# A change to a kernel

A Trainium2 kernel in raw Bass. Each change is traced through the code before it is run; then its result is given, and at the end why.

## The inputs

The reference program's inputs, by name, type and shape:

~~~text
L0_attn_hidden_states: float32 [32, 256, 128]
L0_attn_Wq: float32 [128, 128]
L0_attn_bq: float32 [128]
L0_attn_Wk: float32 [128, 128]
L0_attn_bk: float32 [128]
L0_attn_Wv: float32 [128, 128]
L0_attn_bv: float32 [128]
L0_attn_rel_bias: float32 [32, 16]
L0_ffn_w_up: float32 [512, 128]
L0_ffn_w_down: float32 [128, 512]
L1_attn_w_attn: float32 [128, 384]
L1_attn_b_attn: float32 [384]
L1_attn_w_proj: float32 [128, 128]
L1_attn_b_proj: float32 [128]
L1_ffn_Wr: float32 [128, 8]
L1_ffn_W1: float32 [8, 128, 512]
L1_ffn_b1: float32 [8, 512]
L1_ffn_W2: float32 [8, 512, 128]
L1_ffn_b2: float32 [8, 128]
L2_attn_W_in: float32 [512, 128]
L2_attn_conv_w: float32 [256, 1, 4]
L2_attn_conv_b: float32 [256]
L2_attn_W_x: float32 [96, 256]
L2_attn_W_dt: float32 [256, 64]
L2_attn_b_dt: float32 [256]
L2_attn_log_A: float32 [256, 16]
L2_attn_D_param: float32 [256]
L2_attn_W_out: float32 [128, 256]
L2_attn_ln_w: float32 [128]
L2_attn_ln_b: float32 [128]
L2_ffn_router_weight: float32 [32, 128]
L2_ffn_e_score_bias: float32 [32]
L2_ffn_gate_up_proj: float32 [32, 128, 128]
L2_ffn_down_proj: float32 [32, 128, 64]
L2_ffn_shared_gate_w: float32 [128, 128]
L2_ffn_shared_up_w: float32 [128, 128]
L2_ffn_shared_down_w: float32 [128, 128]
L3_attn_Wz: float32 [128, 128]
L3_attn_bz: float32 [128]
L3_attn_Wh: float32 [128, 128]
L3_attn_bh: float32 [128]
L3_attn_swish_beta: float32 []
L3_attn_ln_gamma: float32 [128]
L3_attn_ln_beta: float32 [128]
L3_ffn_U1: float32 [128, 32]
L3_ffn_V1: float32 [32, 512]
L3_ffn_b1: float32 [512]
L3_ffn_U2: float32 [512, 32]
L3_ffn_V2: float32 [32, 128]
L3_ffn_b2: float32 [128]
~~~

## The kernel

This version passes the check below. Parts that the changes do not touch are left out, as marked.

~~~python
import math
from contextlib import ExitStack
import numpy as np
import concourse.bass as bass
from concourse import mybir
F32 = mybir.dt.float32
BF16 = mybir.dt.bfloat16
HOST_BF16 = mybir.dt.np(BF16)
ALU = mybir.AluOpType
ACT = mybir.ActivationFunctionType
AX = mybir.AxisListType
P = 128
B, S, D = 32, 256, 128
TILES = B * S // P
TB = S // P
H, DH = 16, 8
EPS = 1e-5
def wait(eng, sem, value):
    if not isinstance(value, int) or value > 0:
        eng.wait_ge(sem, value)
# ... lines 21 to 28 left out
    def sb(self, name, shape, dt=F32):
        return self.ctx.enter_context(self.nc.sbuf_tensor(f"{self.name}_{name}", shape, dt))
    def ps(self, name, shape, dt=F32):
        return self.ctx.enter_context(self.nc.psum_tensor(f"{self.name}_{name}", shape, dt))
# ... lines 33 to 39 left out
def norm_factors(nc, res, name, then=None):
    st, mean, rstd, rstd2 = res["stats"], res["mean"], res["rstd"], res["rstd2"]
    with ExitStack() as ctx:
        sc = Scope(nc, ctx, name)
        tmp, dif, var, nvar = (sc.sb(n, [P, TILES]) for n in ("tmp", "dif", "var", "nvar"))
        step, var_ready, root_ready = sc.sem("step"), sc.sem("var_ready"), sc.sem("root_ready")
# ... lines 46 to 79 left out
        def _(a):
            a.wait_ge(var_ready, 1)
            nc.scalar.activation(tmp[:], nvar[:], ACT.Sqrt).then_inc(root_ready, 1)
# ... lines 83 to 102 stand in the diff
GROUPS = TILES // G
def attention(nc, res, name, w, causal):
    x, mean, rstd, stats = res["x"], res["mean"], res["rstd"], res["stats"]
    scale = 1.0 / math.sqrt(DH)
    ROWS, MROW, KM = 3 * 3 * DH, 96, 96
    NPART, BUF, NP = 3, 4, 8
    BAND = 160
    K0Q, K1Q = S, (P if causal else S)
    with ExitStack() as ctx:
        sc = Scope(nc, ctx, name)
# ... lines 113 to 116 left out
        xn = [sc.sb(f"xn{i}", [P, TB, D]) for i in range(2)]
# ... lines 118 to 167 left out
        ident, identb = res["ident"], res["identb"]
# ... lines 169 to 246 left out
                def split(bb):
                    wait(act, s["qk_mm"], bb + 1)
                    wait(act, s["split_done"], bb)
                    wait(act, s["written"], 32 * bb)
                    nc.scalar.activation(qk32[:, 0:S], TURN[:, 0:S], ACT.Identity, bias=bqs[:], scale=scale)\
                        .then_inc(s["qk_ev"], 1)
                    nc.scalar.activation(qk32[:, S:2 * S], TURN[:, S:2 * S], ACT.Identity, bias=bqk[:, 1:2])\
                        .then_inc(s["qk_ev"], 1)
                    wait(act, s["qk_ev"], 2 * bb + 2)
                    nc.scalar.activation(parts[:, :, 0, :], qk32[:].rearrange("p (c q) -> p c q", c=2), ACT.Copy)\
                        .then_inc(s["first_part"], 1)
# ... lines 258 to 457 left out
                        wait(pe, s[sem], times * max(0, min(done, B)) + (1 if u == "R" else 0))
# ... lines 459 to 544 left out
        self.NPART, self.N = NPART, N = 3, 512
# ... lines 546 to 553 left out
        (self.loaded, self.made, self.got, self.seq, self.stored, self.placed, self.crows_stored) = (
            sc.sem("bias_" + n) for n in "loaded made got seq stored placed crows_stored".split())
# ... lines 556 to 560 left out
        NPART, N, lparts = self.NPART, self.N, self.lparts
# ... lines 562 to 578 left out
        N, line, lrest, lparts, seq = self.N, self.line, self.lrest, self.lparts, self.seq
# ... lines 580 to 597 left out
    bf = HOST_BF16
# ... lines 599 to 609 left out
    keep = np.tril(np.ones((P, P), bool))
# ... lines 611 to 614 left out
def normed(nc, v, res, out, g, rstd, inc):
    for t in range(G):
        nc.vector.tensor_scalar(out[:, t], res["x"][:, G * g + t], res["mean"][:, bass.ds(G * g + t, 1)],
                                rstd[:, bass.ds(G * g + t, 1)], ALU.subtract, ALU.mult).then_inc(inc, 1)
# ... lines 619 to 621 left out
def ternary_ffn(nc, res, name, w):
    x, ident = res["x"], res["ident"]
    C = 4
    norm_factors(nc, res, name + "n", then="rms")
    with ExitStack() as ctx:
        sc = Scope(nc, ctx, name)
# ... lines 628 to 630 left out
        xn = [sc.sb(f"xn{i}", [P, G, D]) for i in range(2)]
# ... lines 632 to 637 left out
        U = [sc.ps(f"U{i}", [P, GT]) for i in range(3)]
        OUT = [sc.ps(f"OUT{i}", [P, G, D]) for i in range(2)]
        SS = sc.ps("SS", [P, 512])
        xn_ready, xn_used, xt_ready, up_mm, gelu, sq_done, ss_mm, ms_ready, rms_ready, inv_ready, down_mm, added, half_ready, summed = (
            sc.sem(n) for n in "xn_ready xn_used xt_ready up_mm gelu sq_done ss_mm ms_ready rms_ready inv_ready down_mm added half_ready summed".split())
        block = ctx.enter_context(nc.Block())
        @block.vector
        def _(v):
            nc.vector.memset(half[:], 0.5).then_inc(half_ready, 1)
            def step(g, k, on):
# ... lines 648 to 661 left out
                if on(0):
                    wait(v, inv_ready, 2 * g + 2)
                    wait(v, down_mm, g + 1)
                    for t in range(G):
                        xs = x[:, G * g + t]
                        nc.vector.scalar_tensor_tensor(out=xs, in0=OUT[k][:, t], scalar=inv[:, t:t + 1], in1=xs,
# ... lines 668 to 674 stand in the diff
            def step(g, k, on):
                if on(1):
                    wait(q, summed, 2 * g)
                    for c in range(C):
                        h = hT[(k + 1) % 2][:, c]
                        wait(q, gelu, C * (g + 1) + c + 1)
                        nc.gpsimd.tensor_tensor(sq[(k + 1) % 2][:, c], h, h, ALU.mult).then_inc(sq_done, 1)
# ... lines 682 to 688 stand in the diff
                if on(2):
                    wait(act, xn_used, g + 3)
                    wait(act, up_mm, C * (g + 1))
                    nc.scalar.activation(xnT[k][:], T[:], ACT.Copy).then_inc(xt_ready, 1)
                if on(1):
                    wait(act, sq_done, C * g)
                    wait(act, down_mm, g)
                    for c in range(C):
                        n = C * (g + 1) + c
# ... lines 698 to 704 stand in the diff
                if on(2):
                    wait(pe, xn_ready, G * (g + 3))
# ... lines 707 to 717 left out
                if on(0):
# ... lines 719 to 725 left out
                    for t in range(G):
                        for c in range(C):
# ... lines 728 to 734 stand in the diff
        ab = tmp.sb("ab", [P, 512])
        total, thr = tmp.sb("total", [P, 2]), tmp.sb("thr", [P, 2, 2])
        above, below = tmp.sb("above", [P, 2, 512]), tmp.sb("below", [P, 2, 512])
        TT = tmp.ps("TT", [P, 512])
        loaded, summed, spread, seq = (tmp.sem(n) for n in "loaded summed spread seq".split())
        block = ctx.enter_context(nc.Block())
        both = (wu, wd)
# ... lines 742 to 778 left out
def lowrank_ffn(nc, res, name, w, out):
    x, ident = res["x"], res["ident"]
    C, R = 4, 32
    norm_factors(nc, res, name + "n")
    with ExitStack() as ctx:
        sc = Scope(nc, ctx, name)
# ... lines 785 to 790 left out
        xn = [sc.sb(f"xn{i}", [P, G, D]) for i in range(2)]
# ... lines 792 to 796 left out
        U = [sc.ps(f"U{i}", [P, GT]) for i in range(3)]
        OUT = sc.ps("OUT", [P, G, D])
        loaded, xn_ready, xn_used, xt_ready, p_mm, p_ready, up_mm, gelu, q_mm, q_ready, out_mm, added, stored = (
            sc.sem(n) for n in "loaded xn_ready xn_used xt_ready p_mm p_ready up_mm gelu q_mm q_ready out_mm added stored".split())
# ... lines 801 to 812 left out
        def _(v):
            def step(g, k, on):
# ... lines 815 to 818 left out
                if on(0):
                    wait(v, q_mm, g + 1)
                    wait(v, out_mm, g)
                    nc.vector.tensor_copy(qT[:], QQ[:]).then_inc(q_ready, 1)
                if on(3):
                    wait(v, xn_used, g + 2)
                    normed(nc, v, res, xn[(k + 1) % 2], g + 3, res["rstd"], xn_ready)
                if on(0):
# ... lines 827 to 833 stand in the diff
            def step(g, k, on):
                if on(2):
                    wait(act, xn_used, g + 3)
                    wait(act, p_mm, g + 2)
                    nc.scalar.activation(xnT[:], T[:], ACT.Copy).then_inc(xt_ready, 1)
                if on(1):
                    wait(act, q_mm, g)
                    for c in range(C):
                        n = C * (g + 1) + c
# ... lines 843 to 849 stand in the diff
            def step(g, k, on):
# ... lines 851 to 873 left out
                if on(0):
                    wait(pe, q_ready, g + 1)
                    wait(pe, added, g)
                    for t in range(G):
# ... lines 878 to 884 stand in the diff
    norm_factors(nc, res, name + "n")
    with ExitStack() as ctx:
        sc = Scope(nc, ctx, name)
# ... lines 888 to 891 left out
        xn = [sc.sb(f"xn{i}", [P, G, D]) for i in range(2)]
        xnT = sc.sb("xnT", [P, GT])
        keep, gate = ([sc.sb(f"{n}{i}", [P, GT]) for i in range(2)] for n in ("keep", "gate"))
# ... lines 895 to 901 left out
        Y = [sc.ps(f"Y{i}", [P, G, P]) for i in range(2)]
# ... lines 903 to 912 left out
        def _(act):
            act.wait_ge(nb, 2)
            def step(g, k, on):
                if on(2):
                    wait(act, xn_used, g + 3)
                    wait(act, h_mm, g + 2)
                    nc.scalar.activation(xnT[:], T[:], ACT.Copy).then_inc(xt_ready, 1)
                if on(1):
                    wait(act, seq, 3 * (g + 1) + 3)
                    nc.scalar.activation(sg[:], h[:], ACT.Sigmoid, scale=swish[:]).then_inc(swished, 1)
                if on(2):
                    wait(act, z_mm, g + 3)
# ... lines 925 to 931 stand in the diff
            def step(g, k, on):
                if on(0):
                    wait(q, ve_ready, g + 1)
                    nc.gpsimd.tensor_tensor(root[:], ve[:], power[:], ALU.pow).then_inc(root_ready, 1)
                    wait(q, yn_ready, G * (g + 1))
# ... lines 937 to 943 stand in the diff
            v.wait_ge(loaded, 16 * len(loads))
            nc.vector.tensor_scalar(nbz[:], bz[:], -1.0, None, ALU.mult).then_inc(nb, 1)
            v.wait_ge(nb, 2)
            def step(g, k, on):
# ... lines 948 to 976 left out
                if on(1):
                    wait(v, swished, g + 2)
                    wait(v, turned, g)
                    nc.vector.scalar_tensor_tensor(out=yT[(k + 1) % 2][:], in0=h[:], scalar=swish[:], in1=sg[:],
                                                   op0=ALU.mult, op1=ALU.mult).then_inc(y_ready, 1)
                if on(0):
                    wait(v, root_ready, g + 1)
                    wait(v, yg_ready, 2 * g)
# ... lines 985 to 991 stand in the diff
            def step(g, k, on):
                if on(2):
                    wait(pe, xn_ready, G * (g + 3))
# ... lines 995 to 1003 left out
                if on(1):
                    wait(pe, y_ready, g + 2)
                    wait(pe, yn_ready, G * g)
# ... lines 1007 to 1013 stand in the diff
    N = TILES * P
    K = 2 * N // E
    ROW = D + E
    A = K // P
# ... lines 1018 to 1024 left out
    with ExitStack() as outer:
# ... lines 1026 to 1036 left out
        router_scores(nc, res, so, name, w, wts, E, loads, keep=rows_v)
        choose(nc, res, name, w, wts, E, K, crow, span, rows_v)
        with ExitStack() as ctx:
            sc = Scope(nc, ctx, name + "e")
            NX, NY = 6, 3
# ... lines 1042 to 1228 left out
def by_group(eng, step, groups, items):
    def group(g, j, more):
# ... lines 1231 to 1249 stand in the diff
        kept = [sc.sem(f"kept{i}") for i in range(NX)]
        top, tot = sc.sb("top", [P, TILES]), sc.sb("tot", [P, TILES])
        T = [sc.ps(f"T{i}", [P, GT]) for i in range(2)]
        LG = [sc.ps(f"LG{i}", [P, 512]) for i in range(2)]
        loaded, xn_ready, xn_used, xt_ready, lg_mm, copied, seq, exped = (
            sc.sem(n) for n in "loaded xn_ready xn_used xt_ready lg_mm copied seq exped".split())
        block = ctx.enter_context(nc.Block())
        @block.sync
        def _(sp):
            sp.dma_start(wr[:], w["wr"]).then_inc(loaded, 16)
            loads(sp)
            if keep is not None:
# ... lines 1262 to 1264 left out
                for i in range(NX):
                    wait(sp, kept[i], 16 * (GROUPS // NX))
        @block.scalar
        def _(act):
            def step(g, k, on):
                if on(1):
# ... lines 1271 to 1277 stand in the diff
        def _(pe):
            pe.wait_ge(loaded, 16)
            def step(g, k, on):
                if on(1):
                    wait(pe, xn_ready, G * (g + 2))
                    wait(pe, xt_ready, g)
                    for t in range(G):
                        last = nc.tensor.transpose(T[(k + 1) % 2][:, t * P:t * P + P], xn[(k + 1) % 2 if keep is None else (g + 1) % NX][:, t], ident[:])
                    last.then_inc(xn_used, 1)
                if on(0):
                    wait(pe, xt_ready, g + 1)
                    wait(pe, copied, g - 1)
                    for t in range(G):
# ... lines 1291 to 1297 stand in the diff
                if on(2):
                    wait(v, xn_used, g + 1)
                    if keep is not None:
                        wait(v, kept[(g + 2) % NX], 16 * ((g + 2) // NX))
                    normed(nc, v, res, xn[k if keep is None else (g + 2) % NX], g + 2, res["rstd"], xn_ready)
                if on(0):
# ... lines 1304 to 1310 stand in the diff
            v.wait_ge(seq, 1)
            nc.vector.tensor_tensor(wts[:], wts[:], top[:].unsqueeze(2).to_broadcast(shape), ALU.subtract).then_inc(seq, 1)
# ... lines 1313 to 1322 left out
        sc = Scope(nc, ctx, name + "c")
        same, before = sc.sb("same", [P, P]), sc.sb("before", [P, P])
# ... lines 1325 to 1330 left out
        loaded, turned, seq, counted, total, off_mm, ranked, ended, spread, spanned, weighed = (
            sc.sem(n) for n in "loaded turned seq counted total off_mm ranked ended spread spanned weighed".split())
# ... lines 1333 to 1426 left out
    same = (r[:, None] % 8 == r[None, :] % 8)
    before = same & (r[:, None] < r[None, :])
# ... lines 1429 to 1431 left out
def routed_experts(nc, res, name, w):
    x, ident = res["x"], res["ident"]
    E, PAIRS, TOP = 32, 16, 6
# ... lines 1435 to 1437 left out
        sc = Scope(nc, ctx, name)
        wg, wu, wd = (sc.sb(n, [P, NQ, P]) for n in ("wg", "wu", "wd"))
        wr, bias, fresh = sc.sb("wr", [P, E]), sc.sb("bias", [P, G, E]), sc.sb("fresh", [P, G, E])
        sel = sc.sb("sel", [3 * E, PAIRS, P], BF16)
        zero = sc.sb("zero", [P, GT], BF16)
        xn = sc.sb("xn", [P, G, D])
# ... lines 1444 to 1552 left out
            def split(b, j):
                wait(pool, s["ct_read"], 2 * b + 2)
                wait(pool, s["down_mm"], b * NQ - NQ)
                lo, hi = slice(E, 2 * E), slice(2 * E, 3 * E)
                c1 = cb[j]
                nc.gpsimd.tensor_tensor(cr[hi], cf[hi], c1[hi], ALU.subtract).then_inc(s["cseq"], 1)
                nc.gpsimd.tensor_tensor(c2[hi], cf[hi], c1[hi], ALU.subtract).then_inc(s["cseq"], 1)
                wait(pool, s["cseq"], 2 * b + 2)
                nc.gpsimd.tensor_tensor(c1[hi], cr[hi], c2[hi], ALU.subtract).then_inc(s["c_ready"], 1)
                nc.gpsimd.tensor_tensor(c1[lo], cf[lo], c1[lo], ALU.subtract).then_inc(s["c_ready"], 1)
            split(0, 0)
            def step(g, j, q, more, nxt):
                if q == 12 and more:
                    split(g + 1, 1 - j)
# ... lines 1567 to 1591 left out
            def step(g, j, q, more, nxt):
                if more:
                    if q == 1:
                        evac(g + 1, 1 - j)
                    if q == 5:
                        exps(g + 1)
                    if q == 11:
                        weights(g + 1, 1 - j)
                if nxt:
                    silus(*nxt)
# ... lines 1602 to 1670 left out
def state_space(nc, res, name, w):
    x, ident = res["x"], res["ident"]
    NB, N, CH = GT // S, 16, 2
    norm_factors(nc, res, name + "n", then="norm")
    with ExitStack() as ctx:
        sc = Scope(nc, ctx, name)
        win, cw, wk = sc.sb("win", [P, 4, P]), sc.sb("cw", [P, 4, CH * P]), sc.sb("wk", [P, 4, CH * P])
        wdl, wbc, wdt, wout = (sc.sb(n, [P, CH, P]) for n in ("wdl", "wbc", "wdt", "wout"))
        cbias, bdt, dpar = (sc.sb(n, [P, CH]) for n in ("cbias", "bdt", "dpar"))
# ... lines 1680 to 1685 stand in the diff
        u = [sc.sb(f"u{i}", [P, CH, GT]) for i in range(2)]
        sz = [sc.sb(f"sz{i}", [P, CH, GT]) for i in range(2)]
        dtA = [sc.sb(f"dtA{i}", [P, CH, GT]) for i in range(2)]
        dtu = [sc.sb(f"dtu{i}", [P, CH, GT]) for i in range(2)]
        et = sc.sb("et", [P, CH, GT])
        dtl, bf, br = sc.sb("dtl", [P, GT]), sc.sb("bf", [P, GT]), sc.sb("br", [P, GT])
# ... lines 1692 to 1720 stand in the diff
                sp.dma_start(dst[:], w[n]).then_inc(s["loaded"], 16)
            def step(g, k, on):
                for n in range(N):
                    if on(1) and n == 9:
                        wait(sp, s["m_read"], U * (g + 1) + 5)
                        sp.dma_start(brows[(k + 1) % 2], bf[0:N, :]).then_inc(s["b_out"], 16)
                    if on(0) if n < N - 3 else on(1):
# ... lines 1728 to 1743 stand in the diff
                wait(pool, s["pseq"], 2 * b + 2)
# ... lines 1745 to 1823 stand in the diff
                    last = nc.vector.tensor_tensor(wk[:, t, c * P:c * P + P], win[:, c], cw[:, t, c * P:c * P + P], ALU.mult)
# ... lines 1825 to 1919 stand in the diff
                    if half:
# ... lines 1921 to 1943 stand in the diff
                    if on(0) and n < N - 1:
                        spread_C(g * N + (n + 1), n + 1, k)
                    if on(1) and n == N - 1:
                        wait(pe, s["bc_ready"], 2 * g + 4)
# ... lines 1948 to 1970 stand in the diff
        sel[r, r % 32] = 1.0
# ... lines 1972 to 1975 left out
    step = 8
    with ExitStack() as ctx:
        sc = Scope(nc, ctx, "load")
        loaded = [sc.sem(f"loaded{i}") for i in range(TILES // step)]
# ... lines 1980 to 1999 left out
        sc = Scope(nc, ctx, "g")
        res = {"x": sc.sb("x", [P, TILES, D]), "stats": sc.sb("stats", [P, TILES, 6]),
               "mean": sc.sb("mean", [P, TILES]), "rstd": sc.sb("rstd", [P, TILES]), "rstd2": sc.sb("rstd2", [P, TILES]),
               "ident": sc.sb("ident", [P, P]), "identb": sc.sb("identb", [P, P], BF16),
               "ones": sc.sb("ones", [P, P]),
               "ident_in": a["c_ident"], "identb_in": a["c_identb"], "out": out}
# ... lines 2006 to 2111 left out
~~~

## The check

Each version is built for the chip and then run in the instruction-level simulator with its race detector on. The run must end, and the outputs must be finite and agree with the reference within bounds. A version can fail by a data race, a semaphore race, a deadlock, NaN or inf, wrong values, a read of memory that it has not written, or a refusal by the build. The simulator fills memory that was never written with NaN and refuses most reads of bytes that still belong to an earlier tile.

## Change 1, to the kernel above

~~~diff
--- before.py
+++ after.py
@@ -83,20 +83,8 @@
             if then:
                 a.wait_ge(var_ready, 2)
                 nc.scalar.activation(tmp[:], var[:], ACT.Sqrt).then_inc(root_ready, 1)
-def pipeline(eng, step, n, lead, unroll=2, back=0, peel=1):
-    def static(g):
-        step(g, g % unroll, lambda off: 0 <= g + off < n)
-    start = peel + back + (n - lead - back - peel) % unroll
-    rounds = (n - lead - start) // unroll
-    for g in range(-lead, start):
-        static(g)
-    with eng.Fori(0, rounds) as i:
-        for k in range(unroll):
-            step(i * unroll + (start + k), (start + k) % unroll, lambda off: True)
-    for g in range(n - lead, n + back):
-        static(g)
-def straight(eng, step, n, lead):
-    for g in range(-lead, n):
+def straight(eng, step, n, lead, back=0):
+    for g in range(-lead, n + back):
         step(g, g % 2, lambda off: 0 <= g + off < n)
 G = 4
 GT = G * P
@@ -668,7 +656,7 @@
                                                        op0=ALU.mult, op1=ALU.add).then_inc(added, 1)
                     wait(v, added, G * (g + 1))
                     row_stats(nc, res, g)
-            pipeline(v, step, GROUPS, 3)
+            straight(v, step, GROUPS, 3)
         @block.gpsimd
         def _(q):
             q.wait_ge(half_ready, 1)
@@ -682,7 +670,7 @@
                 if on(0):
                     wait(q, ms_ready, g + 1)
                     nc.gpsimd.tensor_tensor(rms[:], ms[:], half[:], ALU.pow).then_inc(rms_ready, 1)
-            pipeline(q, step, GROUPS, 2)
+            straight(q, step, GROUPS, 2)
         @block.scalar
         def _(act):
             def step(g, k, on):
@@ -698,7 +686,7 @@
                         wait(act, up_mm, n + 1)
                         nc.scalar.activation(hT[(k + 1) % 2][:, c], U[(C * (k + 1) + c) % 2][:],
                                              ACT.Gelu).then_inc(gelu, 1)
-            pipeline(act, step, GROUPS, 2)
+            straight(act, step, GROUPS, 2)
         @block.tensor
         def _(pe):
             def step(g, k, on):
@@ -728,7 +716,7 @@
                             last = nc.tensor.matmul(OUT[k][:, t], hT[k][:, c, t * P:t * P + P], wd[:, c],
                                                     start=(c == 0), stop=(c == C - 1))
                     last.then_inc(down_mm, 1)
-            pipeline(pe, step, GROUPS, 2)
+            straight(pe, step, GROUPS, 2)
 def quantize(nc, res, name, w, wu, wd):
     with ExitStack() as ctx:
         tmp = Scope(nc, ctx, name + "q")
@@ -827,7 +815,7 @@
                     wait(v, out_mm, g + 1)
                     xs = x[:, bass.ds(G * g, G), :]
                     nc.vector.tensor_tensor(xs, xs, OUT[:], ALU.add).then_inc(added, 1)
-            pipeline(v, step, GROUPS, 3)
+            straight(v, step, GROUPS, 3)
         @block.scalar
         def _(act):
             act.wait_ge(loaded, 16 * len(loads))
@@ -843,7 +831,7 @@
                         wait(act, up_mm, n + 1)
                         nc.scalar.activation(hT[(k + 1) % 2][:, c], U[c % 2][:], ACT.Gelu_apprx_tanh,
                                              bias=b1[:, c:c + 1]).then_inc(gelu, 1)
-            pipeline(act, step, GROUPS, 2)
+            straight(act, step, GROUPS, 2)
         @block.tensor
         def _(pe):
             pe.wait_ge(loaded, 16 * len(loads))
@@ -878,7 +866,7 @@
                         nc.tensor.matmul(OUT[:, t], qT[:, t * P:t * P + P], v2[:], start=True, stop=False)
                         last = nc.tensor.matmul(OUT[:, t], res["ones"][0:1, :], b2[:], start=False, stop=True)
                     last.then_inc(out_mm, 1)
-            pipeline(pe, step, GROUPS, 2)
+            straight(pe, step, GROUPS, 2)
 def min_gru(nc, res, name, w):
     x, ident = res["x"], res["ident"]
     NB = GT // S
@@ -925,7 +913,7 @@
                     wait(act, y_ready, g + 1)
                     nc.scalar.activation(keep[k][:], Z[k][:], ACT.Sigmoid, bias=nbz[:], scale=-1.0).then_inc(gates, 1)
                     nc.scalar.activation(gate[k][:], Z[k][:], ACT.Sigmoid, bias=bz[:]).then_inc(gates, 1)
-            pipeline(act, step, GROUPS, 2)
+            straight(act, step, GROUPS, 2)
         @block.gpsimd
         def _(q):
             q.wait_ge(nb, 2)
@@ -937,7 +925,7 @@
                     nc.gpsimd.tensor_tensor(yg[:], yn[:], gamma[:], ALU.mult).then_inc(yg_ready, 1)
                     wait(q, yg_ready, 2 * g + 1)
                     nc.gpsimd.tensor_tensor(yg[:], yg[:], beta[:], ALU.add).then_inc(yg_ready, 1)
-            pipeline(q, step, GROUPS, 2)
+            straight(q, step, GROUPS, 2)
         @block.vector
         def _(v):
             nc.vector.memset(power[:], -0.5).then_inc(nb, 1)
@@ -985,7 +973,7 @@
                     for t in range(G):
                         nc.vector.tensor_scalar(yn[:, t], Y[k][:, t], mv[:, t, 0:1], root[:, t:t + 1],
                                                 ALU.subtract, ALU.mult).then_inc(yn_ready, 1)
-            pipeline(v, step, GROUPS, 2, back=1)
+            straight(v, step, GROUPS, 2, back=1)
         @block.tensor
         def _(pe):
             pe.wait_ge(loaded, 16 * len(loads))
@@ -1007,7 +995,7 @@
                     for t in range(G):
                         last = nc.tensor.transpose(Y[(k + 1) % 2][:, t], yT[(k + 1) % 2][:, t * P:t * P + P], ident[:])
                     last.then_inc(turned, 1)
-            pipeline(pe, step, GROUPS, 2)
+            straight(pe, step, GROUPS, 2)
 def expert_choice(nc, res, name, w):
     x, ident = res["x"], res["ident"]
     E, C = 8, 4
@@ -1231,19 +1219,13 @@
         for e in range(items):
             nxt = (g, j, e + 1) if e + 1 < items else (g + 1, 1 - j, 0) if more else None
             step(g, j, e, more, nxt)
-    group(0, 0, True)
-    group(1, 1, True)
-    with eng.Fori(1, groups // 2 - 1) as i:
-        group(i * 2, 0, True)
-        group(i * 2 + 1, 1, True)
-    group(groups - 2, 0, True)
-    group(groups - 1, 1, False)
+    for g in range(groups):
+        group(g, g % 2, g + 1 < groups)
 def router_scores(nc, res, so, name, w, wts, E, loads, keep=None):
     x, ident = res["x"], res["ident"]
     with ExitStack() as ctx:
         sc = Scope(nc, ctx, name + "r")
         NX = 4 if keep is not None else 2
-        run = straight if keep is not None else pipeline
         wr = sc.sb("wr", [P, E])
         xn = [sc.sb(f"xn{i}", [P, G, D]) for i in range(NX)]
         xnT = [sc.sb(f"xnT{i}", [P, GT]) for i in range(2)]
@@ -1271,7 +1253,7 @@
                     wait(act, xn_used, g + 2)
                     wait(act, lg_mm, g)
                     nc.scalar.activation(xnT[(k + 1) % 2][:], T[(k + 1) % 2][:], ACT.Copy).then_inc(xt_ready, 1)
-            run(act, step, GROUPS, 2)
+            straight(act, step, GROUPS, 2)
             act.wait_ge(seq, 2)
             nc.scalar.activation(wts[:], wts[:], ACT.Exp).then_inc(exped, 1)
         @block.tensor
@@ -1291,7 +1273,7 @@
                         last = nc.tensor.matmul(LG[k][:, t * E:t * E + E], xnT[k][:, t * P:t * P + P], wr[:],
                                                 start=True, stop=True)
                     last.then_inc(lg_mm, 1)
-            run(pe, step, GROUPS, 2)
+            straight(pe, step, GROUPS, 2)
         @block.vector
         def _(v):
             def step(g, k, on):
@@ -1304,7 +1286,7 @@
                     wait(v, lg_mm, g + 1)
                     nc.vector.tensor_copy(wts[:, bass.ds(g * G, G), :],
                                           LG[k][:, 0:G * E].rearrange("p (t e) -> p t e", t=G)).then_inc(copied, 1)
-            run(v, step, GROUPS, 2)
+            straight(v, step, GROUPS, 2)
             v.wait_ge(copied, GROUPS)
             shape = [P, TILES, E]
             nc.vector.tensor_reduce(top[:], wts[:], AX.X, ALU.max).then_inc(seq, 1)
@@ -1680,6 +1662,7 @@
         lnw, lnb = sc.sb("lnw", [P, 1]), sc.sb("lnb", [P, 1])
         la, A = sc.sb("la", [P, CH, N]), sc.sb("A", [P, CH, N])
         sel = sc.sb("sel", [P, 2 * N, P], BF16)
+        shift, grow, lower = (sc.sb(n, [P, TILES]) for n in ("shift", "grow", "lower"))
         PADW = S + 3
         xn = sc.sb("xn", [P, G, D])
         xnp = sc.sb("xnp", [P, NB, PADW])
@@ -1692,29 +1675,24 @@
         b2 = sc.sb("b2", [P, GT], BF16)
         bc = [sc.sb(f"bc{i}", [P, GT], BF16) for i in range(2)]
         Q = 4
-        inp = [[sc.sb(f"inp{i}{c}", [P, GT]) for c in range(CH)] for i in range(Q)]
+        inp = [sc.sb(f"inp{i}", [P, CH, GT]) for i in range(Q)]
         Bs = [sc.sb(f"Bs{i}", [P, GT]) for i in range(Q)]
-        h = [[sc.sb(f"h{i}{c}", [P, GT]) for c in range(CH)] for i in range(2)]
-        hc = [[sc.sb(f"hc{i}{c}", [P, GT]) for c in range(CH)] for i in range(Q)]
+        h = [sc.sb(f"h{i}", [P, CH, GT]) for i in range(2)]
+        hc = [sc.sb(f"hc{i}", [P, CH, GT]) for i in range(Q)]
         yy = sc.sb("yy", [P, CH, GT])
-        tmp = sc.sb("tmp", [P, G, D])
+        dA = [sc.ps(f"dA{i}", [P, CH, GT]) for i in range(2)]
         Y = [sc.ps(f"Y{c}", [P, GT]) for c in range(CH)]
         CC = sc.ps("CC", [P, GT])
-        M = [sc.ps(f"M{i}", [P, GT]) for i in range(2)]
-        R = 3
-        dA = [sc.ps(f"dA{i}", [P, GT]) for i in range(R)]
+        M = sc.ps("M", [P, GT])
         brows = nc.dram_tensor(name + "_brows", [2, N, GT], F32, kind="Internal").ap()
-        names = ("loaded set_up seta xn_ready f_mm m_read pseq bc_ready fseq ln_done dt_ready b_out cc_mm "
-                 "dA_done mulB scanned mulC y_mm y_read yseq y_ready out_mm oseq").split()
+        names = ("loaded set_up seta xn_ready f_mm m_read u_ready sz_ready pseq bc_ready capped ln_done dt_clipped dtu_done "
+                 "dt_ready b_out cc_mm dA_done mulB scanned mulC y_mm y_read y_ready out_mm grown summed").split()
         s = {n: sc.sem(n) for n in names}
         block = ctx.enter_context(nc.Block())
         loads = [(win, "win"), (cw, "cw"), (wdl, "wdl"), (wbc, "wbc"), (wdt, "wdt"), (wout, "wout"), (cbias, "cbias"),
                  (bdt, "bdt"), (dpar, "dpar"), (lnw, "lnw"), (lnb, "lnb"), (la, "la"), (sel, "sel")]
         U = 9
-        W2 = CH * N
         b_in = [sc.sem(f"b_in{i}") for i in range(Q)]
-        bank = [u % R for u in range(W2)]
-        back = [u - max(v for v in range(-W2, u) if bank[v % W2] == bank[u]) for u in range(W2)]
         @block.sync
         def _(sp):
             for dst, n in loads:
@@ -1728,16 +1706,15 @@
                         if n == N - 3:
                             wait(sp, s["b_out"], 16 * (g + 2))
                         kk, nn = (k, n + 3) if n < N - 3 else ((k + 1) % 2, n + 3 - N)
-                        m = g * N + (n + 3)
-                        wait(sp, s["mulB"], 2 * (m + 1 - Q))
+                        wait(sp, s["mulB"], g * N + (n + 3) + 1 - Q)
                         sp.dma_start(Bs[nn % Q][:], bass.AP(brows.tensor, (kk * N + nn) * GT, [[0, P], [1, GT]]))\
                             .then_inc(b_in[nn % Q], 16)
-            pipeline(sp, step, GROUPS, 1, back=1)
+            straight(sp, step, GROUPS, 1, back=1)
         @block.gpsimd
         def _(pool):
             def split(b, j):
                 wait(pool, s["m_read"], U * b + 5)
-                wait(pool, s["mulB"], 2 * (N * (b - 1) + 11))
+                wait(pool, s["mulB"], N * (b - 1) + 12)
                 lo, hi = slice(32, 64), slice(64, 96)
                 nc.gpsimd.tensor_tensor(br[hi], bf[hi], bc[j][hi], ALU.subtract).then_inc(s["pseq"], 1)
                 nc.gpsimd.tensor_tensor(b2[hi], bf[hi], bc[j][hi], ALU.subtract).then_inc(s["pseq"], 1)
@@ -1745,79 +1722,114 @@
                 nc.gpsimd.tensor_tensor(bc[j][hi], br[hi], b2[hi], ALU.subtract).then_inc(s["bc_ready"], 1)
                 nc.gpsimd.tensor_tensor(bc[j][lo], bf[lo], bc[j][lo], ALU.subtract).then_inc(s["bc_ready"], 1)
                 wait(pool, s["bc_ready"], 2 * b + 2)
-            def mulB(m, n, k, g):
-                wait(pool, b_in[n % Q], 16 * (g * (N // Q) + (n // Q + 1)))
-                for c in range(CH):
-                    wait(pool, s["scanned"], 2 * m + (c + 1 - 2 * Q))
-                    nc.gpsimd.tensor_tensor(inp[n % Q][c][:], dtu[k][:, c], Bs[n % Q][:], ALU.mult)\
-                        .then_inc(s["mulB"], 1)
+            def mulB(m, n, k):
+                wait(pool, b_in[n % Q], 16 * (m // Q + 1))
+                wait(pool, s["scanned"], m + 1 - Q)
+                nc.gpsimd.tensor_tensor(inp[n % Q][:], dtu[k][:], Bs[n % Q][:].unsqueeze(1).to_broadcast([P, CH, GT]),
+                                        ALU.mult).then_inc(s["mulB"], 1)
+            def steps(b, j):
+                wait(pool, s["dt_clipped"], b + 1)
+                nc.gpsimd.tensor_tensor(dtu[j][:], dtA[j][:], u[j][:], ALU.mult).then_inc(s["dtu_done"], 1)
+                wait(pool, s["dtu_done"], b + 1)
+                nc.gpsimd.memset(dtA[j][:].rearrange("p c (b s) -> p (c b) s", b=NB)[:, :, 0:1], 1e25)\
+                    .then_inc(s["dt_ready"], 1)
             def step(g, k, on):
                 for n in range(N):
+                    if n < N - 2 and on(0):
+                        mulB(g * N + (n + 2), n + 2, k)
+                    if on(-1) and n == 1:
+                        wait(pool, s["y_read"], g * CH)
+                        wait(pool, s["sz_ready"], g)
+                        wait(pool, s["out_mm"], g - 1)
+                        nc.gpsimd.tensor_tensor(yy[:], yy[:], sz[(k + 1) % 2][:], ALU.mult).then_inc(s["y_ready"], 1)
                     if on(1) and n == 9:
                         split(g + 1, (k + 1) % 2)
-                    if n < N - 2 and on(0):
-                        mulB(g * N + (n + 2), n + 2, k, g)
+                    if on(1) and n == 13:
+                        steps(g + 1, (k + 1) % 2)
                     if n >= N - 2 and on(1):
-                        if n == N - 2:
-                            wait(pool, s["dt_ready"], g + 2)
-                        mulB(g * N + (n + 2), n + 2 - N, (k + 1) % 2, g + 1)
-            pipeline(pool, step, GROUPS, 1, back=1)
+                        mulB(g * N + (n + 2), n + 2 - N, (k + 1) % 2)
+            straight(pool, step, GROUPS, 1, back=1)
         @block.scalar
         def _(act):
             act.wait_ge(s["loaded"], 16 * len(loads))
             nc.scalar.activation(A[:], la[:], ACT.Exp).then_inc(s["seta"], 1)
-            act.wait_ge(s["set_up"], 3)
+            act.wait_ge(s["set_up"], 6)
             def front(g, k, n):
                 b, j = g + 1, (k + 1) % 2
+                if n == 0:
+                    wait(act, s["f_mm"], U * (b - 1) + 1)
+                    for t in range(G):
+                        at = b * G + t
+                        nc.scalar.activation(xn[:, t], x[:, at], ACT.Identity, bias=shift[:, at:at + 1],
+                                             scale=res["rstd2"][:, at:at + 1]).then_inc(s["xn_ready"], 1)
                 if n == 1:
                     wait(act, s["f_mm"], U * b + 1)
-                    nc.scalar.activation(xnp[:, :, 3:PADW], M[0][:].rearrange("p (b s) -> p b s", b=NB), ACT.Identity,
+                    nc.scalar.activation(xnp[:, :, 3:PADW], M[:].rearrange("p (b s) -> p b s", b=NB), ACT.Identity,
                                          bias=lnb[:], scale=lnw[:]).then_inc(s["m_read"], 1)
+                if n in (3, 5):
+                    c = (n - 3) // 2
+                    wait(act, s["y_read"], CH * g)
+                    wait(act, s["f_mm"], U * b + 2 + c)
+                    nc.scalar.activation(u[j][:, c], M[:], ACT.Identity, bias=cbias[:, c:c + 1]).then_inc(s["m_read"], 1)
                 if n == 6:
-                    wait(act, s["y_ready"], g)
-                    for c in range(CH):
-                        wait(act, s["f_mm"], U * b + 2 + c)
-                        nc.scalar.activation(u[j][:, c], M[(1 + c) % 2][:], ACT.Silu, bias=cbias[:, c:c + 1])\
-                            .then_inc(s["m_read"], 1)
+                    wait(act, s["m_read"], U * b + 3)
+                    nc.scalar.activation(u[j][:], u[j][:], ACT.Silu).then_inc(s["u_ready"], 1)
                 if n == 7:
                     wait(act, s["f_mm"], U * b + 4)
-                    nc.scalar.activation(dtl[:], M[1][:], ACT.Copy).then_inc(s["m_read"], 1)
+                    nc.scalar.activation(dtl[:], M[:], ACT.Copy).then_inc(s["m_read"], 1)
                 if n == 8:
                     wait(act, s["f_mm"], U * b + 5)
                     wait(act, s["bc_ready"], 2 * b)
                     wait(act, s["b_out"], 16 * b)
-                    nc.scalar.activation(bf[:], M[0][:], ACT.Copy)
-                    nc.scalar.activation(bc[j][:], M[0][:], ACT.Copy).then_inc(s["m_read"], 1)
+                    nc.scalar.activation(bf[:], M[:], ACT.Copy)
+                    nc.scalar.activation(bc[j][:], M[:], ACT.Copy).then_inc(s["m_read"], 1)
                 if n in (9, 10):
                     c = n - 9
                     wait(act, s["f_mm"], U * b + 6 + c)
-                    wait(act, s["dt_ready"], b)
-                    nc.scalar.activation(et[:, c], M[(1 + c) % 2][:], ACT.Exp, bias=bdt[:, c:c + 1])\
-                        .then_inc(s["m_read"], 1)
+                    wait(act, s["dt_clipped"], b)
+                    nc.scalar.activation(et[:, c], M[:], ACT.Exp, bias=bdt[:, c:c + 1]).then_inc(s["m_read"], 1)
+                if n == 12:
+                    wait(act, s["capped"], b + 1)
+                    nc.scalar.activation(et[:], et[:], ACT.Ln, bias=1.0).then_inc(s["ln_done"], 1)
+                if n in (11, 12):
+                    c = n - 11
+                    wait(act, s["y_ready"], g)
+                    wait(act, s["f_mm"], U * b + 8 + c)
+                    nc.scalar.activation(sz[j][:, c], M[:], ACT.Copy).then_inc(s["m_read"], 1)
                 if n == 13:
-                    for c in range(CH):
-                        wait(act, s["f_mm"], U * b + 8 + c)
-                        nc.scalar.activation(sz[j][:, c], M[(1 + c) % 2][:], ACT.Silu).then_inc(s["m_read"], 1)
-                if n == 12:
-                    wait(act, s["fseq"], 4 * b + 1)
-                    nc.scalar.activation(et[:], et[:], ACT.Ln, bias=1.0).then_inc(s["ln_done"], 1)
+                    wait(act, s["m_read"], U * b + 9)
+                    nc.scalar.activation(sz[j][:], sz[j][:], ACT.Silu).then_inc(s["sz_ready"], 1)
+            def grow_rows(g):
+                for t in range(G):
+                    at = g * G + t
+                    nc.scalar.activation(x[:, at], x[:, at], ACT.Identity, bias=lower[:, at:at + 1],
+                                         scale=grow[:, at:at + 1]).then_inc(s["grown"], 1)
+            def decay(m, n, k):
+                wait(act, s["scanned"], m - 1)
+                for c in range(CH):
+                    nc.scalar.activation(dA[m % 2][:, c], dtA[k][:, c], ACT.Exp, scale=A[:, c, n:n + 1])\
+                        .then_inc(s["dA_done"], 1)
             def step(g, k, on):
                 for n in range(N):
-                    if on(0) if n < N - 1 else on(1):
-                        kk, nn = (k, n + 1) if n < N - 1 else ((k + 1) % 2, 0)
-                        if nn == 0:
+                    if n < N - 2 and on(0):
+                        decay(g * N + (n + 2), n + 2, k)
+                    if n >= N - 2 and on(1):
+                        if n == N - 2:
                             wait(act, s["dt_ready"], g + 2)
-                        for c in range(CH):
-                            un = 2 * nn + c
-                            wait(act, s["scanned"], g * W2 + (2 * (n + 1) + c + 1 - back[un]))
-                            nc.scalar.activation(dA[bank[un]][:], dtA[kk][:, c], ACT.Exp, scale=A[:, c, nn:nn + 1])\
-                                .then_inc(s["dA_done"], 1)
+                        decay(g * N + (n + 2), n + 2 - N, (k + 1) % 2)
                     if on(1):
                         front(g, k, n)
-            pipeline(act, step, GROUPS, 1, back=1)
+                    if on(-1) and n == 2:
+                        grow_rows(g - 1)
+            straight(act, step, GROUPS, 1, back=1)
         @block.vector
         def _(v):
             nc.vector.memset(xnp[:], 0.0).then_inc(s["set_up"], 1)
+            nc.vector.scalar_tensor_tensor(out=shift[:], in0=res["mean"][:], scalar=-1.0, in1=res["rstd2"][:],
+                                           op0=ALU.mult, op1=ALU.mult).then_inc(s["set_up"], 1)
+            nc.vector.scalar_tensor_tensor(out=lower[:], in0=res["mean"][:], scalar=-1.0, in1=res["rstd"][:],
+                                           op0=ALU.mult, op1=ALU.mult).then_inc(s["set_up"], 1)
+            nc.vector.tensor_scalar(grow[:], res["rstd"][:], 1.0, None, ALU.add).then_inc(s["set_up"], 1)
             v.wait_ge(s["loaded"], 16 * len(loads))
             for c in range(CH):
                 for t in range(4):
@@ -1825,95 +1837,74 @@
             last.then_inc(s["set_up"], 1)
             v.wait_ge(s["seta"], 1)
             nc.vector.tensor_scalar(A[:], A[:], -1.0, None, ALU.mult).then_inc(s["set_up"], 1)
+            CAP = math.expm1(0.1 - 0.001)
             def front(g, k, n):
                 b, j = g + 1, (k + 1) % 2
-                if n == 0:
-                    wait(v, s["f_mm"], U * (b - 1) + 1)
-                    normed(nc, v, res, xn, b, res["rstd2"], s["xn_ready"])
                 if n == 11:
                     wait(v, s["m_read"], U * b + 7)
-                    nc.vector.tensor_scalar(et[:], et[:], 1.0, None, ALU.min).then_inc(s["fseq"], 1)
+                    nc.vector.tensor_scalar(et[:], et[:], CAP, None, ALU.min).then_inc(s["capped"], 1)
                 if n == 13:
                     wait(v, s["ln_done"], b + 1)
-                    nc.vector.tensor_scalar(et[:], et[:], 0.001, 0.001, ALU.add, ALU.max).then_inc(s["fseq"], 1)
-                    wait(v, s["fseq"], 4 * b + 2)
-                    nc.vector.scalar_tensor_tensor(out=dtu[j][:], in0=et[:], scalar=0.1, in1=u[j][:],
-                                                   op0=ALU.min, op1=ALU.mult).then_inc(s["fseq"], 1)
-                    nc.vector.tensor_scalar(dtA[j][:], et[:], 0.1, None, ALU.min).then_inc(s["fseq"], 1)
-                    wait(v, s["fseq"], 4 * b + 4)
-                    nc.vector.memset(dtA[j][:].rearrange("p c (b s) -> p (c b) s", b=NB)[:, :, 0:1], 1e25)\
-                        .then_inc(s["dt_ready"], 1)
+                    nc.vector.tensor_scalar(dtA[j][:], et[:], 0.001, 0.001, ALU.add, ALU.max).then_inc(s["dt_clipped"], 1)
             def finish(g, k, n):
-                xs = x[:, bass.ds(g * G, G), :]
+                xs = x[:, g * G:g * G + G, :]
                 if n == 0:
-                    wait(v, s["y_mm"], g * W2 + W2)
+                    wait(v, s["y_mm"], (g + 1) * N * CH)
                     wait(v, s["out_mm"], g)
                     for c in range(CH):
                         nc.vector.scalar_tensor_tensor(out=yy[:, c], in0=u[k][:, c], scalar=dpar[:, c:c + 1],
                                                        in1=Y[c][:], op0=ALU.mult, op1=ALU.add).then_inc(s["y_read"], 1)
-                if n == 1:
-                    wait(v, s["y_read"], g * CH + CH)
-                    nc.vector.tensor_tensor(yy[:], yy[:], sz[k][:], ALU.mult).then_inc(s["y_ready"], 1)
-                if n == 3:
-                    for t in range(G):
-                        nc.vector.tensor_scalar(tmp[:, t], x[:, g * G + t], res["mean"][:, bass.ds(g * G + t, 1)],
-                                                res["rstd"][:, bass.ds(g * G + t, 1)], ALU.subtract, ALU.mult)\
-                            .then_inc(s["oseq"], 1)
-                if n == 4:
-                    wait(v, s["oseq"], g * 6 + 4)
-                    nc.vector.tensor_tensor(xs, xs, tmp[:], ALU.add).then_inc(s["oseq"], 1)
                 if n == 15:
                     wait(v, s["out_mm"], g + 1)
-                    wait(v, s["oseq"], g * 6 + 5)
-                    nc.vector.tensor_tensor(xs, xs, M[1][:].rearrange("p (t d) -> p t d", t=G), ALU.add)\
-                        .then_inc(s["oseq"], 1)
-                    wait(v, s["oseq"], g * 6 + 6)
+                    wait(v, s["grown"], G * (g + 1))
+                    nc.vector.tensor_tensor(xs, xs, M[:].rearrange("p (t d) -> p t d", t=G), ALU.add)\
+                        .then_inc(s["summed"], 1)
+                    wait(v, s["summed"], g + 1)
                     row_stats(nc, res, g)
             def step(g, k, on):
                 if on(0):
                     wait(v, s["dt_ready"], g + 1)
                 for n in range(N):
-                    m = g * W2 + 2 * n
+                    m = g * N + n
                     if on(0):
-                        for c in range(CH):
-                            wait(v, s["mulB"], m + (c + 1))
-                            wait(v, s["dA_done"], m + (c + 1))
-                            wait(v, s["mulC"], m + (c - 3))
-                            nc.vector.tensor_tensor_scan(h[n % 2][c][:], dA[bank[2 * n + c]][:], inp[n % Q][c][:], 0.0,
-                                                         ALU.mult, ALU.add).then_inc(s["scanned"], 1)
+                        wait(v, s["mulB"], m + 1)
+                        wait(v, s["dA_done"], CH * (m + 1))
+                        wait(v, s["mulC"], m - 1)
+                        nc.vector.tensor_tensor_scan(h[n % 2][:].rearrange("p c q -> p (c q)"),
+                                                     dA[m % 2][:].rearrange("p c q -> p (c q)"),
+                                                     inp[n % Q][:].rearrange("p c q -> p (c q)"), 0.0,
+                                                     ALU.mult, ALU.add).then_inc(s["scanned"], 1)
                     if on(-1):
                         finish(g - 1, (k + 1) % 2, n)
                     if on(0):
-                        wait(v, s["cc_mm"], g * N + (n + 1))
-                        for c in range(CH):
-                            wait(v, s["scanned"], m + (c + 1))
-                            wait(v, s["y_mm"], m + (c + 1 - 2 * Q))
-                            nc.vector.tensor_tensor(hc[n % Q][c][:], h[n % 2][c][:], CC[:], ALU.mult)\
-                                .then_inc(s["mulC"], 1)
+                        wait(v, s["cc_mm"], m + 1)
+                        wait(v, s["scanned"], m + 1)
+                        wait(v, s["y_mm"], CH * (m + 1 - Q))
+                        nc.vector.tensor_tensor(hc[n % Q][:], h[n % 2][:], CC[:].unsqueeze(1).to_broadcast([P, CH, GT]),
+                                                ALU.mult).then_inc(s["mulC"], 1)
                     if on(1):
                         front(g, k, n)
-            pipeline(v, step, GROUPS, 1, back=1)
+            straight(v, step, GROUPS, 1, back=1)
         @block.tensor
         def _(pe):
-            pe.wait_ge(s["set_up"], 2)
+            pe.wait_ge(s["set_up"], 5)
             def claim(b, i):
-                if i == 1:
-                    wait(pe, s["oseq"], 6 * (b - 2))
-                wait(pe, s["m_read"], U * b + max(i - 1, 0))
+                if i == 0:
+                    wait(pe, s["summed"], b - 2)
+                wait(pe, s["m_read"], U * b + i)
             def front(g, k, n):
                 b, j = g + 1, (k + 1) % 2
                 if n == 1:
                     wait(pe, s["xn_ready"], G * (b + 1))
                     claim(b, 0)
                     for t in range(G):
-                        last = nc.tensor.transpose(M[0][:, t * P:t * P + P], xn[:, t], ident[:])
+                        last = nc.tensor.transpose(M[:, t * P:t * P + P], xn[:, t], ident[:])
                     last.then_inc(s["f_mm"], 1)
                 if n in (2, 3, 4, 5):
                     c, half = divmod(n - 2, 2)
                     if not half:
                         claim(b, 1 + c)
-                        wait(pe, s["m_read"], U * b + 1)
-                    out = M[(1 + c) % 2][:].rearrange("p (b s) -> p b s", b=NB)
+                    out = M[:].rearrange("p (b s) -> p b s", b=NB)
                     for t in (2 * half, 2 * half + 1):
                         last = nc.tensor.matmul(out, wk[:, t, c * P:c * P + P], xnp[:, :, t:t + S],
                                                 start=(t == 0), stop=(t == 3))
@@ -1921,23 +1912,23 @@
                         last.then_inc(s["f_mm"], 1)
                 if n in (7, 8):
                     i, wt = ((3, wdl), (4, wbc))[n - 7]
-                    wait(pe, s["m_read"], U * b + 3)
+                    wait(pe, s["u_ready"], b + 1)
                     claim(b, i)
                     for c in range(CH):
-                        last = nc.tensor.matmul(M[i % 2][:], wt[:, c], u[j][:, c], start=(c == 0), stop=(c == CH - 1))
+                        last = nc.tensor.matmul(M[:], wt[:, c], u[j][:, c], start=(c == 0), stop=(c == CH - 1))
                     last.then_inc(s["f_mm"], 1)
                 if n in (9, 10):
                     c = n - 9
                     claim(b, 5 + c)
-                    nc.tensor.matmul(M[(5 + c) % 2][:], wdt[:, c], dtl[:], start=True, stop=True).then_inc(s["f_mm"], 1)
+                    nc.tensor.matmul(M[:], wdt[:, c], dtl[:], start=True, stop=True).then_inc(s["f_mm"], 1)
                 if n in (11, 12):
                     c = n - 11
                     claim(b, 7 + c)
-                    out = M[(7 + c) % 2][:].rearrange("p (b s) -> p b s", b=NB)
+                    out = M[:].rearrange("p (b s) -> p b s", b=NB)
                     nc.tensor.matmul(out, win[:, CH + c], xnp[:, :, 3:PADW], start=True, stop=True)\
                         .then_inc(s["f_mm"], 1)
             def spread_C(m, n, k):
-                wait(pe, s["mulC"], 2 * m)
+                wait(pe, s["mulC"], m)
                 nc.tensor.matmul(CC[:], sel[:, N + n], bc[k][:], start=True, stop=True).then_inc(s["cc_mm"], 1)
             def step(g, k, on):
                 for n in range(N):
@@ -1948,23 +1939,23 @@
                         spread_C(g * N + N, 0, (k + 1) % 2)
                     if on(1):
                         front(g, k, n)
-                    if on(-1) and n == 14:
+                    if on(-1) and n == 13:
                         wait(pe, s["y_ready"], g)
                         if on(1):
-                            wait(pe, s["m_read"], U * (g + 1) + 8)
+                            wait(pe, s["m_read"], U * (g + 1) + 9)
                         for t in range(G):
                             for c in range(CH):
-                                last = nc.tensor.matmul(M[1][:, t * P:t * P + P], yy[:, c, t * P:t * P + P],
+                                last = nc.tensor.matmul(M[:, t * P:t * P + P], yy[:, c, t * P:t * P + P],
                                                         wout[:, c], start=(c == 0), stop=(c == CH - 1))
                         last.then_inc(s["out_mm"], 1)
                     if on(0):
                         if n == 0:
                             wait(pe, s["y_read"], CH * g)
+                        wait(pe, s["mulC"], g * N + n + 1)
                         for c in range(CH):
-                            wait(pe, s["mulC"], g * W2 + (2 * n + c + 1))
-                            nc.tensor.matmul(Y[c][:], ident[:], hc[n % Q][c][:], start=(n == 0), stop=(n == N - 1))\
+                            nc.tensor.matmul(Y[c][:], ident[:], hc[n % Q][:, c], start=(n == 0), stop=(n == N - 1))\
                                 .then_inc(s["y_mm"], 1)
-            pipeline(pe, step, GROUPS, 1, back=1)
+            straight(pe, step, GROUPS, 1, back=1)
 def state_constants():
     sel = np.zeros((P, 32, P), HOST_BF16)
     for r in range(96):
~~~

### Trace

1. The hunks in order.
 - `pipeline` (with `Fori`) is removed. `straight` gains `back=0`, and all callers are renamed.
 - `by_group` becomes a static loop, and `run` in `router_scores` is replaced.
 - `state_space` buffers: new `shift`, `grow`, `lower` [P, TILES]. `inp`, `h`, `hc` are merged over CH. `tmp` is dropped. `dA` becomes two [P, CH, GT] PSUM tensors, and `M` becomes one bank.
 - Sync: the `mulB` count per n falls from 2 to 1.
 - Pool: `split`, `mulB`, new `steps`, and the `yy*sz` product.
 - Act: new xn normalisation, u/sz copies followed by Silu, `grow_rows`, and `decay` two steps ahead.
 - Vector: set-up, cap, clip, one scan over CH*GT, and the final sum.
 - PE: `claim`, a single M, and the `out` matmul moved to n == 13.

2. Loop forms. TILES = 64, G = 4, GROUPS = 16. `straight(eng, step, 16, 1, back=1)` runs g = -1..16 with k = g % 2, so g = -1 gives k = 1. `on(off)` is 0 <= g+off < 16. In `group(g, g % 2, g+1 < groups)`, the last call has more = False, as before. Both sequences match the old unrolled ones.

3. PSUM space: `dA` takes 2 tensors × 2 × 512 × 4 = 4096 bytes, so 4 banks. Y takes 2, CC 1, M 1. The total is 8 banks, exactly full at 16 KiB; the old total was 2+1+2+3 = 8. SBUF: three new tensors add 768 bytes, while `tmp` (2048 bytes) goes and the merged buffers keep their size.

4. Operands. The scan reads dA (PSUM, two banks) and inp (SBUF), so it has one PSUM input. The hc multiply reads h (SBUF) and CC (PSUM, broadcast). Pool touches only dtu, Bs, yy, sz, u and dtA, all SBUF. Each activation into dA writes one bank. Can one scan run across both channels? At c = 1, s = 0, dtA is 1e25, because the memset covers column 0 of each of the (c b) segments; A is negative, so exp gives 0 and the state resets.

5. Set-up count. `set_up` receives memset, shift, lower, grow (4), wk `last` (5), A (6). Act needs 6: A, shift, grow and lower are then finished. PE needs 5. All six increments come from Vector, so is the value 5 unambiguous? They share one engine's queue, and the Trainium skill says VectorE is strict FIFO; the passing code had the same one-queue counting. A waits for `seta`, whose increment precedes Act's own wait for 6, so there is no cycle. The reads of `mean`, `rstd` and `rstd2` come after `norm_factors`, in a later block.

6. Act `front` at n = 0, b = 0: f_mm >= -8 passes at once. It writes xn and counts 4. For b = 1 it waits f_mm >= 10, where 9 is all of group 0 and 10 is the transpose of b = 1. The value is U*(b-1)+1 = 1 for b = 1: the transpose of b = 0, which read xn. This is right.
 Does x of group b race with another writer? Vector's sum and `grow_rows` touch earlier groups, and x is ready on entry.

7. M chain. The read order per group is xnp(1), u0(2), u1(3), dtl(4), bc(5), et0(6), et1(7), sz0(8), sz1(9). `claim(b, i)` waits m_read >= 9b+i before write i, so every earlier reader has finished. The out matmul for g-1 runs at n == 13 of step g and waits m_read >= 9(g+1)+9, which closes group b = g+1. The next transpose waits `summed` >= b-2. At b = g+2 this is `summed` >= g, and Vector's sum for g-1 raises it to g. In the tail on(1) is false: at g = 15 no front runs, and at g = 15 n = 13 out for 14 writes M after the old front reads. At g = 16 out for 15 writes M while the sum for 14 may still be reading. PE there waits y_ready >= 16. Pool issues that at g = 16, n = 1, after y_read >= 32, which Vector's finish(15) raises at g = 16, n = 0, behind the sum for 14 in queue order and behind `summed` >= 15. It is closed.

8. xnp: Act rewrites it at n = 1 for b, after f_mm >= 9b+1. PE's transpose b was issued after matmuls 7 and 8 of b-1, which read xnp, and m_read >= 9b followed their completion. It is closed. The conv reads of xnp follow claim(b,1), m_read >= 9b+1.

9. u[j]: written at n = 3 and 5 for b = g+1, j = (g+1)%2, which is the buffer of g-1. It waits y_read >= 2g, finish(g-1)'s reads, and Pool's `steps(g-1)` preceded those. Silu waits m_read >= 9b+3, then u_ready. Pool's `steps` reads u after dt_clipped, which descends from et, f_mm 6, dtl and PE's u_ready wait. Vector's finish is downstream too. dtl, rewritten at f_mm 9b+4, follows the last group's wdt matmuls.

10. et: Exp waits dt_clipped >= b, the last read. Cap waits m_read 9b+7, Ln waits capped, clip waits ln_done. CAP = expm1(0.099), so log1p gives 0.099, plus 0.001 is 0.1, equal to the old min at 0.1. The old min at 1.0 was only a guard.
 Act emits Ln at n = 12 after sz0 at n = 11. Within n = 12, Ln comes first, then sz1. sz0 at n = 11 waits y_ready >= g.

11. Deadlock question around y_ready. Act in step g, n = 11 needs y_ready >= g, Pool's product for g-1 at step g, n = 1. That Pool product needs y_read >= 2g, from Vector finish(g-1) at step g, n = 0, after scan(g,0) and y_mm >= 32g. Pool also needs sz_ready >= g, done at step g-1, n = 13, and out_mm >= g-1, PE step g-1, n = 13. Pool emits mulB(g*16+3) before it, needing scanned >= 16g. Vector's scan(g,0) needs mulB 16g+1 and dA_done, both issued in step g-1. No cycle.

12. dtA/dtu: at step g, n = 13 Vector rewrites dtA[(g+1)%2], last read by decay(g-1), and waits ln_done; Vector's scans of g-1 consumed that dA. Pool's `steps(g+1)` at n = 13 writes dtu after its own mulBs of g-1, in Pool order and with scanned waits that required them. Then mulB at n = 14 reads dtu through its own eight cores, the same partitions per core. It waits neither dtu_done nor dt_ready itself, but `steps` waited dtu_done >= b+1. The memset of dtA finishes with dt_ready, which Act and Vector await: Act at n == 14 waits dt_ready >= g+2.

13. Cycle check at n = 13: PE's out for g-1 waits m_read 9(g+1)+9, i.e. sz1 at Act n = 12, from f_mm 9b+9 at PE n = 12. PE at n = 13 first issues spread_C(n+1 = 14), needing mulC >= 16g+14, i.e. Vector's hc at n = 13; then PE holds out before Y at n = 13. Vector hc n = 13 needs cc_mm 16g+14, issued at PE n = 12. Vector n = 12 and 13 need dA_done for n <= 13, issued by Act at n <= 11. Act at n = 12 waits capped, from Vector n = 11. Vector n = 13 waits ln_done from Act n = 12. Each points backward.

14. dA slots: decay(m) writes dA[m%2] after scanned >= m-1, meaning scan m-2 is done. Scan m reads it after dA_done >= 2(m+1). h[n%2]: scan waits mulC >= m-1, so product m-2 is done. inp: mulB waits scanned >= m-3, scan m-4 is done. hc: y_mm >= 2(m-3). CC: spread m waits mulC >= m. Bs: the DMA for m waits mulB >= m-3, the read of m-4; b_in is 16(m//4+1). All correct. At the start, g = -1 issues decay with n = 14, 15 giving m = 0, 1. `split` waits mulB >= 16(b-1)+12 before rewriting bc[j]: at Pool n = 9 of g = b-1, mulBs up to n+2 = 10 have been emitted, plus possibly none more.

15. Count for that wait. At Pool step g = b-1, the mulB at n emits m = 16g+n+2 before `split`, so at n = 9 the mulB of m = 16g+11 has been issued. The total is then 16g+12 increments (m = 0..16g+11). The wait is 16g+12, satisfied exactly by Pool's own past instructions. What does it protect? bc[j] of g-1: PE's spread_C reads of g-1 ended at step g-1; Act had rewritten bc[j] before `split`, after m_read >= 9b+4. Act's rewrite at n = 8 waits f_mm 9b+5, issued by PE at n = 8 of step g, after all those spreads in PE's FIFO. It is closed.

16. yy: Vector finish(g-1) waits out_mm >= g-1, so out g-2's read is done; Pool's product waits y_read; PE's out waits y_ready >= g. sz[j] of b = g+1 is rewritten after y_ready >= g, the product of g-1 on the same parity. Silu then waits m_read 9b+9.
 Y: PE at n = 0 waits y_read >= 2g, but that wait sits after spread_C and front(n = 0), which depend on mulC of scan(g,0) only. finish needs y_mm 32g, already issued. Fine.

17. x residual: `grow_rows(g-1)` at step g, n = 2 computes x*(rstd+1) - mean*rstd, equal to x + (x-mean)*rstd. Its earlier reader of x is Act's xn, in the same queue one step before and awaited via xn_ready by PE, whose later f_mm Act waited on. Vector's sum waits grown >= 4g, and xn for b at n = 0 uses `shift` = -mean*rstd2. `row_stats` waits `summed`, then rewrites stats (lines left out); if it wrote `mean` or `rstd`, the factors are already copied, yet Act's `rstd2` is still read; its name points to stats alone.

18. Same-queue Act writes: bf and bc at n = 8, only the second counted, as the kept lines did. A bank conflict: do Act's decay writes and the scan share a bank? dA[0] and dA[1] occupy separate bank pairs. Act reads M while PE writes only after m_read. Vector's sum of M for g-1 at n = 15 against PE's transpose at n = 1 of step g+1 is held by `summed`. Could Act read M at n = 0..1 earlier? Its f_mm wait follows the transpose.

19. Weighing: no open access remains. The riskiest is the single M bank, shared by nine products and the out matmul; `wait(pe, s["m_read"], U * (g + 1) + 9)` and `wait(pe, s["summed"], b - 2)` close it. The residual risk is in numerical bounds and left-out lines. The forecast is a pass.

Verdict before the run: it passes the check (chance of passing: 77 in 100).

### Result

The version passed the check. It also gave the right result on a Trainium2 chip.

## Why change 1 passed

A near version failed with a data race:

~~~text
RaceCondition: Serialization hazard (Pool instruction with Q7 core 4 reading SBUF partitions 64-79 then Pool instruction with Q7 core 0 reading SBUF partitions 64-79): the earlier instruction is Pool instruction #575 and engine Pool is only synchronized with Pool instructions through #574 when the current instruction issues; two Q7 cores both reading, or both writing, the same 16 SBUF partitions at the same time can corrupt data and hang the Pool engine (seen on trn2 hardware). Make the Pool engine wait for the earlier instruction's completion before it issues the current one.
Earlier instruction:
[cut]
~~~

From that version to this one:

~~~diff
--- before.py
+++ after.py
@@ -1715,5 +1715,5 @@
             def split(b, j):
                 wait(pool, s["m_read"], U * b + 5)
-                wait(pool, s["mulB"], N * (b - 1) + 11)
+                wait(pool, s["mulB"], N * (b - 1) + 12)
                 lo, hi = slice(32, 64), slice(64, 96)
                 nc.gpsimd.tensor_tensor(br[hi], bf[hi], bc[j][hi], ALU.subtract).then_inc(s["pseq"], 1)
~~~

The tightest place is the start of `split` on the Pool queue. `mulB` spans all 128 partitions, so its core 4 takes partitions 64-79. The first `split` operand is `bf[hi]` with `hi` = 64:96, and cores count from the operand's start partition, so there core 0 takes 64-79. Two cores may then touch the same partitions at once unless Pool waits for the `mulB` to complete. The core mapping is a settled fact and the rule is the message's; the Trainium skill agrees that consecutive Pool instructions do not hold the cores back from each other.

The change also moved the multiply: `mulB(g * N + (n + 2), n + 2, k)` now stands before `split` in the loop body. At n = 9 of step g = b-1 the last `mulB` issued is m = 16g+11, so the `mulB` instructions issued by then give 16g+12 increments in all. `wait(pool, s["mulB"], N * (b - 1) + 12)` covers exactly these.

The near version waited for `+ 11`, leaving that last `mulB` open. Its message says Pool is synchronized only through #574 while #575 is the earlier instruction: likely that `mulB`, against the first `split` subtraction. In the passing kernel before the change, `split` came ahead of that step's `mulB`, so `2 * (N * (b - 1) + 11)` was the full count.

The trace in hindsight. The pass was reached without its deciding reason. Step 15 counts 16g+12 correctly, but asks what the wait protects and answers only "bc[j] of g-1", which `mulB` does not read; its real work is to keep two Q7 cores off the same partitions.

Step 3: "= 4096 bytes" is false; 2 × 2 × 512 × 4 is 8192 bytes, four banks. Step 4: "Pool touches only dtu, Bs, yy, sz, u and dtA" is false; Pool also writes `inp`, and `split` reads `bf` and reads and writes `bc`, `br` and `b2`, the operands at partitions 64-96 that matter here. Step 6: "For b = 1 it waits f_mm >= 10" is false; the value is 1, as its later words say. Step 11: "sz_ready >= g, done at step g-1, n = 13" is false; the front of group g-1 runs at step g-2, so that count is reached one step earlier, and the absence of a cycle still holds. Step 14: "up to n+2 = 10" is false; n = 9 gives 11, which step 15 corrects. Step 19 names "the single M bank" as riskiest and misses the wait with no slack.

Step 17: "one step before" is false; Act's xn reads x of group g-1 at step g-2, two steps before `grow_rows(g-1)`, still ahead in the same queue. Its reading of `row_stats` rested on left-out lines; the pass leaves no fault there in the simulator, and the chip run gave the right result.

To carry over. When Pool instructions are reordered around one whose operands start at another partition, recount the completion wait in front of it, so that it includes the last Pool instruction now issued before it whose partitions overlap on different cores.
